# A change to a kernel

A Trainium2 kernel in raw Bass. Each change is traced through the code before it is run; then its result is given, and at the end why.

## The inputs

From the reference program:

~~~python
kernel_name = 'mk_xattn_seq_d1_seqx_r4_860e7f'
~~~

The reference program's inputs, by name, type and shape:

~~~text
x: float32 [8, 256, 320]
ctx_2048: float32 [8, 120, 512]
fside_Bx4x4_0: float32 [8, 4, 4]
L0_xattn_w_q: float32 [320, 320]
L0_xattn_w_k: float32 [512, 320]
L0_xattn_w_v: float32 [512, 320]
L0_xattn_w_k_ip: float32 [512, 320]
L0_xattn_w_v_ip: float32 [512, 320]
L0_xattn_w_out: float32 [320, 320]
L0_xattn_b_out: float32 [320]
~~~

## The kernel

This version passes the check below. Parts that the changes do not touch are left out, as marked.

~~~python
import itertools
from contextlib import ExitStack
import concourse.bass as bass
from concourse import mybir
F32 = mybir.dt.float32
F32R = mybir.dt.float32r
ALU = mybir.AluOpType
ACT = mybir.ActivationFunctionType
X = mybir.AxisListType.X
P = 128
B, S, D, C = 8, 256, 320, 512
H, DH = 20, 16
TEXT, IP = 112, 8
KEYS = TEXT + IP
BOX = IP // 2
GRID = 16
PAIRS = H // 2
QT = S // P
CC = C // P
XC = 3
DP = XC * P
GROUP = 4
GROUPS = H // GROUP
HPC = P // DH
SCALE = float(DH) ** -0.5
NEG = -10000.0 / SCALE
STACK = 3 * 32
SHIFT = 4
XG = 0
YG = XG + 1
SECOND = YG + QT
LOWER = SECOND + 1
SHIFT_ROWS = LOWER + 1
SMALL = SHIFT_ROWS + 2
IDENT = SMALL
SUM_COLS = IDENT + P
BLOCK = SUM_COLS + 3 * 32
CONSTS = BLOCK + DP
# ... lines 39 to 60 left out
def build(nc, xT, x, ctxT, ctx_ipT, bbox, wq, wk, wv, wk_ip, wv_ip, w_out, b_out, consts, out):
    ctx = ExitStack()
    with ctx:
        def sb(name, shape, dt=F32):
            return ctx.enter_context(nc.sbuf_tensor(name, shape, dt))
        def sem(name):
            return ctx.enter_context(nc.semaphore(name))
        k_dram = nc.dram_tensor("k_dram", (2, PAIRS, 2, DH, B, KEYS), F32, kind="Internal").ap()
        vip_dram = nc.dram_tensor("vip_dram", (IP, B, DP), F32, kind="Internal").ap()
        q_dram = nc.dram_tensor("q_dram", (2, 2, DP // 32, 32, S), F32, kind="Internal").ap()
# ... lines 71 to 80 left out
        cip_h, cip_l = (sb(n, [P, CC, P], F32R) for n in ("cip_h", "cip_l"))
        key_w = sb("key_w", [P, 4, CC * DP], F32R)
        wk_h, wk_l, wkip_h, wkip_l = (key_w[:, n].rearrange("p (j n) -> p j n", j=CC) for n in range(4))
        key_w_flat = key_w[:].rearrange("p s n -> p (s n)")
        wq_h, wq_l = (sb(n, [P, XC, DP], F32R) for n in ("wq_h", "wq_l"))
        wv_h, wv_l = (sb(n, [P, CC, D], F32R) for n in ("wv_h", "wv_l"))
        wo_h, wo_l = (sb(n, [P, XC, D], F32R) for n in ("wo_h", "wo_l"))
        late = sb("late", [P, 2 * XC * B * KEYS])
        ot, oi, on = (late[:, n * XC * S:(n + 1) * XC * S].rearrange("p (c n) -> p c n", c=XC) for n in range(3))
        at_x = 3 * XC * S
        x_res, y = (late[:, at_x + n * QT * D:at_x + (n + 1) * QT * D].rearrange("p (t n) -> p t n", t=QT)
                    for n in range(2))
        rz = late[:, at_x + 2 * QT * D:at_x + 2 * QT * D + 2 * S].rearrange("p (k n) -> p k n", k=2)
        kc = late[:].bitcast(F32R).rearrange("p (s m b n) -> p s m b n", s=2, m=XC, b=B)
        kc_h, kc_l = ([kc[:, n, m] for m in range(XC)] for n in range(2))
        half_keys = [slice(half * B // 2 * TEXT, (half + 1) * B // 2 * TEXT) for half in range(2)]
        box = sb("box", [P, B, BOX, 4])
        inside = sb("inside", [P, QT, B, BOX])
        some = sb("some", [P, QT, B])
        mask = sb("mask", [P, QT, B, IP])
        bias = sb("bias", [P, D])
        x_raw = sb("x_raw", [P, XC, S])
        wq_raw, wv_raw = sb("wq_raw", [P, XC, DP]), sb("wv_raw", [P, CC, D])
        x_h, x_l = (sb(n, [P, XC, S], F32R) for n in ("x_h", "x_l"))
        q_h, q_l = (sb(n, [P, XC, S], F32R) for n in ("q_h", "q_l"))
        qs = [sb("qs0", [P, PAIRS, S], F32R),
              key_w_flat[:, 2 * CC * DP:2 * CC * DP + PAIRS * S].rearrange("p (a n) -> p a n", a=PAIRS)]
        ks = [sb("ks0", [P, PAIRS, 2, KEYS], F32R),
              key_w_flat[:, 0:PAIRS * 2 * KEYS].rearrange("p (a s n) -> p a s n", a=PAIRS, s=2)]
        v = [sb(f"v{k}", [TEXT, H, 32]) for k in range(2)]
        negmax = sb("negmax", [P, QT, 2, PAIRS])
        shift = sb("shift", [64, S], F32R)
        shift_h, shift_l = shift[0:H], shift[32:32 + H]
        ips = sb("ips", [P, QT, H, IP])
        ipd = sb("ipd", [P, QT, H, IP])
        ipe = sb("ipe", [P, QT, H, IP])
        ipm = sb("ipm", [P, QT, H])
        ipz = sb("ipz", [P, QT, H])
        ipr = sb("ipr", [P, QT, H])
        ipp = sb("ipp", [P, QT, XC * HPC, IP])
        pip = sb("pip", [P, XC, S], F32R)
        vipn = sb("vipn", [B * IP, DP])
        vm = sb("vm", [P, DP])
        vr = [sb(f"vr{k}", [P, DP]) for k in range(2)]
        vip_h, vip_l = (sb(n, [P, DP], F32R) for n in ("vip_h", "vip_l"))
        on_h, on_l = (ctx_hl[:, 1, n * XC * S:(n + 1) * XC * S].rearrange("p (c n) -> p c n", c=XC) for n in range(2))
        log_z = sb("log_z", [P, 2, S])
        xb = sb("xb", [P, QT, D])
        bank = [ctx.enter_context(nc.psum_tensor(f"bank{i}", [P, 512], F32)) for i in range(8)]
# ... lines 130 to 133 left out
        oz_bank = bank[4:6]
        spare = bank[6:8]
        v_bank = bank[2:6]
        wk_ctx_in = [sem(f"wk_ctx_in{j}") for j in range(CC)]
        kip_in, vip_w_in, wq_in, wv_in, wo_in = (sem(n) for n in ("kip_in", "vip_w_in", "wq_in", "wv_in", "wo_in"))
        con_in, bias_in = sem("con_in"), sem("bias_in")
        x_in, xres_in, grid_in, box_in = (sem(n) for n in ("x_in", "xres_in", "grid_in", "box_in"))
        vr_in = [sem(f"vr_in{k}") for k in range(2)]
        ks_in, qs_in = ([sem(f"{n}{part}") for part in range(2)] for n in ("ks_in", "qs_in"))
        high, low, late_high = (sem(n) for n in ("high", "low", "late_high"))
        wv_low, vip_low, wo_low = (sem(n) for n in ("wv_low", "vip_low", "wo_low"))
        ctx_in = sem("ctx_in")
        zeroed, ones_set, mask_ready, mask_step = (sem(n) for n in ("zeroed", "ones_set", "mask_ready", "mask_step"))
        k_ready, kh_done, kl_done, k_stored = (sem(n) for n in ("k_ready", "kh_done", "kl_done", "k_stored"))
        vipn_ready, vipn_done, vipn_stored = (sem(n) for n in ("vipn_ready", "vipn_done", "vipn_stored"))
        xh_done, xl_done = sem("xh_done"), sem("xl_done")
        q_ready, qh_done, ql_done, q_stored = (sem(n) for n in ("q_ready", "qh_done", "ql_done", "q_stored"))
        va_ready, va_done, v_done = sem("va_ready"), sem("va_done"), sem("v_done")
        a_ready, a_max, a_used = sem("a_ready"), sem("a_max"), sem("a_used")
        shift_ready, sh_done, sl_done, shift_in = (sem(n) for n in ("shift_ready", "sh_done", "sl_done", "shift_in"))
        ipm_done, ipd_done, ipe_done, ipz_done, ipr_done, ipp_done = (
            sem(n) for n in ("ipm_done", "ipd_done", "ipe_done", "ipz_done", "ipr_done", "ipp_done"))
        ipt_ready, pih_done, pil_done = sem("ipt_ready"), sem("pih_done"), sem("pil_done")
        vm_done, viph_done, vip_done = sem("vm_done"), sem("viph_done"), sem("vip_done")
        oip_ready, oi_done = sem("oip_ready"), sem("oi_done")
        b_ready, p_done, z_ready, oz_ready = (sem(n) for n in ("b_ready", "p_done", "z_ready", "oz_ready"))
        log_done, seed_done, zr_done, rz_done = (sem(n) for n in ("log_done", "seed_done", "zr_done", "rz_done"))
        ot_done, on_done, onh_done, onl_done = (sem(n) for n in ("ot_done", "on_done", "onh_done", "onl_done"))
        out_ready, xb_done, y_done, y_stored = (sem(n) for n in ("out_ready", "xb_done", "y_done", "y_stored"))
        splits = []
        for j in range(CC):
            splits.append((wk_ctx_in[j], 32, wk_h[:, j, :], wk_l[:, j, :], w_raw[:, 0, j, :]))
            splits.append((wk_ctx_in[j], 32, *(t[:, j, half_keys[0]] for t in (ctx_h, ctx_l, ctx_raw))))
        FIRST_SPLIT = len(splits)
        splits.append((kip_in, 32, cip_h[:], cip_l[:], cip_raw[:]))
        splits.append((kip_in, 32, wkip_h[:], wkip_l[:], w_raw[:, 1]))
        KIP_SPLIT = len(splits)
        splits.append((wq_in, 16, wq_h[:], wq_l[:], wq_raw[:]))
        Q_SPLIT = len(splits)
        splits.append((ctx_in, 16, *(t[:, :, half_keys[1]] for t in (ctx_h, ctx_l, ctx_raw))))
        K_SPLIT = len(splits)
        wo_raw, wvip_raw = w_raw[:, 0, 0:XC, 0:D], w_raw[:, 1]
        wvip_h, wvip_l = wkip_h, wkip_l
        EARLY = 6
        pair_parts = (slice(0, EARLY), slice(EARLY, PAIRS))
        late_splits = [(wv_in, wv_h[:], wv_l[:], wv_raw[:]), (vip_w_in, wvip_h[:], wvip_l[:], wvip_raw),
                       (wo_in, wo_h[:], wo_l[:], wo_raw)]
        def chunk_heads(c):
            if c < 2:
                return [(j, 4 * c + j, ab, ab) for ab in range(2) for j in range(4)]
            return [(j, 8 + j // 2, j % 2, 2) for j in range(4)]
        def exists(b):
            return not isinstance(b, int) or 0 <= b < B
        def b_banks(b):
            return b_bank if exists(b + 1) else b_bank + a_bank
        def sums_apart(b, c):
            return not exists(b + 1) and c > 0
        def sums(b, k, c):
            return a_bank[c - 1][:, 0:S] if sums_apart(b, c) else oz_bank[(k + c) % 2][:, S:2 * S]
        def ip_bank(b, k, part):
            return oz_bank[(k + part) % 2] if exists(b + 2) else spare[part]
        def every_step(engine, step):
            for b in range(B):
                step(b, b % 2)
        block = ctx.enter_context(nc.Block())
        @block.sync
        def _(sp):
# ... lines 201 to 206 left out
            sp.dma_start(x_raw[:], xT[0]).then_inc(x_in, 16)
            sp.dma_start(wq_raw[:], wq).then_inc(wq_in, 16)
            sp.dma_start(ctx_raw[:, :, half_keys[1]], ctxT[:, :, half_keys[1]]).then_inc(ctx_in, 16)
            sp.dma_start(wv_raw[:], wv).then_inc(wv_in, 16)
            sp.dma_start(box[:].rearrange("p b m c -> p (b m c)"), bbox.partition_broadcast(P)).then_inc(box_in, 16)
            sp.dma_start(con[:, SMALL:], consts[:, SMALL:]).then_inc(con_in, 16)
            sp.wait_ge(high, KIP_SPLIT)
            sp.wait_ge(low, KIP_SPLIT)
            sp.dma_start(wvip_raw, wv_ip).then_inc(vip_w_in, 16)
            sp.dma_start(wo_raw, w_out).then_inc(wo_in, 16)
            sp.dma_start(bias[:], b_out.partition_broadcast(P)).then_inc(bias_in, 16)
            def keys(c, k, blk, part):
                pairs = pair_parts[part]
                for ab in range(2):
                    r = 32 * blk + DH * ab
                    sp.dma_start(ks[k][r:r + DH, pairs, ab, :].bitcast(F32),
                                 k_dram[blk % 2, pairs, ab, :, c, :].rearrange("p d n -> d p n")).then_inc(ks_in[part], 16)
            def store_queries(c, k):
                if c >= 2:
                    for part in range(2):
                        sp.wait_ge(qs_in[part], 16 * 3 * (c - 1))
                for part, (done, tile) in enumerate(((qh_done, q_h), (ql_done, q_l))):
                    sp.wait_ge(done, 2 * (c + 1))
                    sp.dma_start(q_dram[k, part].rearrange("(m j) r n -> (j r) m n", m=XC),
                                 tile[:].bitcast(F32)).then_inc(q_stored, 16)
            def queries(c, k, part):
                sp.wait_ge(q_stored, 16 * 2 * (c + 1))
                pairs = pair_parts[part]
                for blk, low_half in enumerate((0, 0, 1)):
                    sp.dma_start(qs[k][32 * blk:32 * blk + 32, pairs, :].bitcast(F32),
                                 q_dram[k, low_half, pairs].rearrange("a r n -> r a n")).then_inc(qs_in[part], 16)
            def shifts(c, k):
                for r, done, rows in ((STACK, sh_done, shift_h), (STACK + 2, sl_done, shift_l)):
                    sp.wait_ge(done, c + 1)
                    sp.dma_start(qs[k][r:r + 2, :, :].bitcast(F32), rows.bitcast(F32)).then_inc(shift_in, 16)
            def store(b):
                sp.wait_ge(y_done, QT * (b + 1))
                sp.dma_start(out[b].rearrange("(t p) d -> p t d", p=P), y[:]).then_inc(y_stored, 16)
            def residual(b):
                if not (isinstance(b, int) and b == 0):
                    sp.wait_ge(xb_done, b)
                sp.dma_start(x_res[:], x[b].rearrange("(t p) d -> p t d", p=P)).then_inc(xres_in, 16)
            def load_x(c):
                sp.wait_ge(xl_done, c)
                sp.wait_ge(xh_done, c)
                sp.dma_start(x_raw[:], xT[c]).then_inc(x_in, 16)
            def load_vr(c, k):
                if c > 1:
                    sp.wait_ge(vm_done, c - 1)
                for n in range(2):
                    sp.dma_start(vr[k][64 * n:64 * n + 64],
                                 vip_dram[:, c].unsqueeze(0).to_broadcast([HPC, IP, DP])).then_inc(vr_in[k], 16)
            def step(b, k):
                if exists(b - 1) and exists(b + 3):
# ... lines 261 to 279 left out
                if exists(b - 1):
                    store(b - 1)
            load_x(1)
            def store_keys(half):
                sp.wait_ge(kh_done, 4 + XC * half)
                sp.wait_ge(kl_done, 4 + XC * half)
                own = slice(half * B // 2, (half + 1) * B // 2)
                for part in range(2):
                    rows = k_dram[part].rearrange("p a d b n -> (p a d) b n")[0:2 * P, own]
                    sp.dma_start(rows.rearrange("(m r) b n -> r m (b n)", m=2),
                                 kc[:, part, 0:2, own].bitcast(F32).rearrange("p m b n -> p m (b n)")).then_inc(k_stored, 16)
                for part in range(2):
                    sp.dma_start(k_dram[part].rearrange("p a d b n -> (p a d) b n")[2 * P:D, own],
                                 kc[0:D - 2 * P, part, 2, own].bitcast(F32)).then_inc(k_stored, 16)
            store_keys(0)
            store_queries(0, 0)
            sp.wait_ge(zeroed, 4)
            sp.wait_ge(k_stored, 16 * 4)
            for part in range(2):
                for blk in range(3):
                    keys(0, 0, blk, part)
                queries(0, 0, part)
            load_x(2)
            sp.wait_ge(vipn_done, 1)
            sp.dma_start(vip_dram.rearrange("k b n -> (k b) n"), vipn[:]).then_inc(vipn_stored, 16)
            sp.wait_ge(zeroed, 5)
            for part in range(2):
                sp.wait_ge(ks_in[part], 16 * 6)
                for blk in range(3):
                    keys(1, 1, blk, part)
            store_queries(1, 1)
            store_keys(1)
            for part in range(2):
                sp.wait_ge(qs_in[part], 16 * 3)
                queries(1, 1, part)
            sp.wait_ge(vipn_stored, 16)
            load_vr(0, 0)
            load_vr(1, 1)
            shifts(0, 0)
            load_x(3)
            sp.wait_ge(k_stored, 16 * 8)
# ... lines 321 to 324 left out
        def _(pe):
            def three(out_ap, products, start=True, stop=True):
                for n, (lhsT, rhs) in enumerate(products):
                    mm = pe.matmul(out_ap, lhsT, rhs, start=start and n == 0, stop=stop and n == len(products) - 1)
                return mm
            def image_keys():
                pe.wait_ge(high, KIP_SPLIT)
                pe.wait_ge(low, KIP_SPLIT)
                for m in range(XC):
                    mm = three(ip_key_bank[:, 64 * m:64 * m + 64],
                               [(w[:, j, m * P:(m + 1) * P], t[:, j, 0:B * IP]) for j in range(CC)
                                for w, t in ((wkip_h, cip_h), (wkip_h, cip_l), (wkip_l, cip_h))])
                mm.then_inc(k_ready, 1)
            def project_k(half):
                for j in range(CC):
                    if half == 0:
                        pe.wait_ge(high, 2 * j + 2)
                        pe.wait_ge(low, 2 * j + 2)
                    for m in range(XC):
                        w_hi, w_lo = (w[:, j, m * P:(m + 1) * P] for w in (wk_h, wk_l))
                        n = half_keys[half]
                        mm = three(bank[2 * m + half][:, 0:448],
                                   [(w_hi, ctx_h[:, j, n]), (w_hi, ctx_l[:, j, n]), (w_lo, ctx_h[:, j, n])],
                                   start=j == 0, stop=j == CC - 1)
                        if j == CC - 1:
                            mm.then_inc(k_ready, 1)
            def image_values():
                pe.wait_ge(late_high, 2)
                pe.wait_ge(vip_low, 1)
                three(spare[1][:, 0:DP],
                      [(t[:, j, :], w[:, j, :]) for j in range(CC)
                       for t, w in ((cip_h, wvip_h), (cip_h, wvip_l), (cip_l, wvip_h))]).then_inc(vipn_ready, 1)
            def project_q(c):
                pe.wait_ge(xh_done, c + 1)
                pe.wait_ge(xl_done, c + 1)
                for m in range(XC):
                    cols = slice(m * P, (m + 1) * P)
                    prods = [(w[:, j, cols], t[:, j, :]) for j in range(2)
                             for w, t in ((wq_h, x_h), (wq_h, x_l), (wq_l, x_h))]
                    prods += [(wq_h[:, 2, cols], x_l[:, 2, :]), (wq_l[:, 2, cols], x_l[:, 2, :])]
                    mm = three(spare[m // 2][:, S * (m % 2):S * (m % 2) + S], prods)
                    if m:
                        mm.then_inc(q_ready, 1)
            def project_v(b):
                if b >= 4:
                    pe.wait_ge(va_done, b - 3)
                n = slice(b * TEXT, (b + 1) * TEXT)
                three(v_bank[b % 4][0:TEXT, 0:D],
                      [(t[:, j, n], w[:, j, :]) for j in range(CC)
                       for t, w in ((ctx_h, wv_h), (ctx_h, wv_l), (ctx_l, wv_h))]).then_inc(va_ready, 1)
            def a_free(c, n):
                if n in (0, EARLY):
                    pe.wait_ge(qs_in[n // EARLY], 16 * 3 * (c + 1))
                    pe.wait_ge(ks_in[n // EARLY], 16 * 6 * (c + 1))
                if n >= 2 or not (isinstance(c, int) and c == 0):
                    pe.wait_ge(a_used, 2 * GROUPS * c + n - 1)
            def mul_a(k, n):
                t, g = n % QT, n // QT
                for p in range(2):
                    mm = pe.matmul(a_bank[n % 2][:, 2 * KEYS * p:2 * KEYS * (p + 1)],
                                   qs[k][0:STACK, 2 * g + p, t * P:(t + 1) * P],
                                   ks[k][0:STACK, 2 * g + p, :, :].rearrange("p a n -> p (a n)"),
                                   start=True, stop=True)
                mm.then_inc(a_ready, 1)
            def score_a(c, k, n):
                a_free(c, n)
                mul_a(k, n)
            def transpose_max(c):
                pe.wait_ge(a_used, 2 * GROUPS * c + 2 * GROUPS - 1)
                pe.wait_ge(a_max, 2 * GROUPS * (c + 1))
                for t in range(QT):
                    mm = pe.transpose(max_bank[0:H, t * P:(t + 1) * P], negmax[:, t].rearrange("p a n -> p (a n)"), ident)
                mm.then_inc(shift_ready, 1)
            def b_free(b, p):
                if p == 0:
                    pe.wait_ge(shift_in, 32 * (b + 1))
                    pe.wait_ge(ones_set, 4 if b else 2)
                banks = b_banks(b)
                if p >= len(banks):
                    pe.wait_ge(p_done, PAIRS * b + p + 1 - len(banks))
                elif p < 2 and not (isinstance(b, int) and b == 0):
                    pe.wait_ge(p_done, PAIRS * b + p - 1)
            def mul_b(b, k, p):
                banks = b_banks(b)
                for ab in range(2):
                    mm = pe.matmul(banks[p % len(banks)][0:TEXT, S * ab:S * ab + S],
                                   ks[k][0:STACK + SHIFT, p, ab, 0:TEXT],
                                   qs[k][0:STACK + SHIFT, p, :], start=True, stop=True)
                mm.then_inc(b_ready, 1)
            def score_b(b, k, p):
                b_free(b, p)
                mul_b(b, k, p)
            def transpose_ip(b, k, part):
                if part == 0:
                    pe.wait_ge(con_in, 16)
                    pe.wait_ge(ipp_done, b + 1)
                for c in (2,) if part == 0 else (0, 1):
                    for t in range(QT):
                        at = S * (c % 2) + t * P
                        mm = pe.transpose(ip_bank(b, k, part)[0:HPC * IP, at:at + P],
                                          ipp[:, t, HPC * c:HPC * (c + 1), :].rearrange("p h n -> p (h n)"), ident)
                mm.then_inc(ipt_ready, 1)
            def image_out(b, part):
                if part == 0:
                    pe.wait_ge(pih_done, 2 * (b + 1))
                    pe.wait_ge(pil_done, 2 * (b + 1))
                    pe.wait_ge(vip_done, b + 1)
                for c in (0, 1) if part == 0 else (2,):
                    cols = slice(c * P, (c + 1) * P)
                    mm = three(spare[1 - part][:, S * (c % 2):S * (c % 2) + S],
                               [(w[:, cols], pip[:, c, :]) for w in (vip_h, vip_l)])
                mm.then_inc(oip_ready, 1)
            def text_out(b, k, c):
                pe.wait_ge(p_done, PAIRS * b + (4, 8, 10)[c])
# ... lines 439 to 449 left out
                if sums_apart(b, c):
                    mm.then_inc(oz_ready, 1)
            def text_sums(b, k, c):
                apart = sums_apart(b, c)
                if apart:
                    pe.wait_ge(p_done, PAIRS * b + (4, 8, 10)[c])
                heads = chunk_heads(c)
                for n, (j, p, ab, cols) in enumerate(heads):
                    mm = pe.matmul(sums(b, k, c)[32 * j:32 * j + 32, :],
                                   con[0:TEXT, SUM_COLS + 32 * cols:SUM_COLS + 32 * cols + 32],
                                   probs[:, p, S * ab:S * ab + S],
                                   start=apart and n < 4, stop=n >= len(heads) - 4, skip_group_check=True)
                mm.then_inc(z_ready if apart else oz_ready, 1)
            def project_out(b, t, chunks=range(XC)):
                q = slice(t * P, (t + 1) * P)
                for j in chunks:
                    if t == 0:
                        pe.wait_ge(onh_done, XC * b + j + 1)
                        pe.wait_ge(onl_done, XC * b + j + 1)
                    prods = (((on_h, wo_h), (on_h, wo_l), (on_l, wo_h)) if j < XC - 1 else
                             ((on_l, wo_h), (on_l, wo_l)))
                    mm = three(spare[t][:, 0:D], [(o[:, j, q], w[:, j, :]) for o, w in prods],
                               start=j == 0, stop=j == XC - 1)
                if j == XC - 1:
                    mm.then_inc(out_ready, 1)
            def step(b, k):
                c = b + 1
# ... lines 477 to 482 left out
                def more_a(n):
                    for _ in range(n):
                        score_a(c, 1 - k, a.pop(0))
                def both(p):
                    n = a.pop(0)
                    a_free(c, n)
                    b_free(b, p)
                    mul_a(1 - k, n)
                    mul_b(b, k, p)
# ... lines 492 to 534 left out
                if exists(b + 2):
                    pe.wait_ge(ql_done, 2 * (b + 3))
                image_out(b, 0)
                both(7)
# ... lines 539 to 570 left out
            image_keys()
            pe.wait_ge(high, Q_SPLIT)
            pe.wait_ge(low, Q_SPLIT)
            project_q(0)
            pe.wait_ge(high, K_SPLIT)
            pe.wait_ge(low, K_SPLIT)
            pe.wait_ge(kl_done, 4)
            project_k(1)
            pe.wait_ge(ql_done, 2)
            image_values()
            pe.wait_ge(late_high, 1)
# ... lines 582 to 588 left out
            for n in range(2, 2 * GROUPS):
                score_a(0, 0, n)
                if n % 2 and n < 9:
                    project_v((n - 1) // 2)
            pe.wait_ge(ql_done, 4)
            transpose_max(0)
            for b in range(4, B):
# ... lines 596 to 605 left out
        def _(act):
            copy = nc.scalar.copy
            nc.scalar.preload_act_table_set("natural_log_exp_and_others")
            def split(n):
                loaded, count, hi, _, raw = splits[n]
                act.wait_ge(loaded, count)
                copy(hi, raw).then_inc(high, 1)
            def split_x(c):
                act.wait_ge(x_in, 16 * (c + 1))
                copy(x_h[:, 0:2, :], x_raw[:, 0:2, :])
                nc.scalar.mul(x_h[:, 2, :], x_raw[:, 2, :], con[:, LOWER:LOWER + 1]).then_inc(xh_done, 1)
            def high_keys(m, half):
                n = XC * half + half + m + 1
                act.wait_ge(k_ready, n)
                copy(kc_h[m][:, 4 * half:4 * half + 4, 0:TEXT],
                     bank[2 * m + half][:, 0:448].rearrange("p (b n) -> p b n", b=4)).then_inc(kh_done, 1)
            def high_image_keys():
                act.wait_ge(k_ready, XC + 1)
                for m in range(XC):
                    ins = copy(kc_h[m][:, :, TEXT:KEYS],
                               ip_key_bank[:, 64 * m:64 * m + 64].rearrange("p (n b) -> p b n", b=B))
                ins.then_inc(kh_done, 1)
            def late_split(n):
                loaded, hi, _, raw = late_splits[n]
                act.wait_ge(loaded, 16)
                copy(hi, raw).then_inc(late_high, 1)
            for n in range(KIP_SPLIT):
                split(n)
            act.wait_ge(grid_in, 16)
            split_x(0)
            split(Q_SPLIT - 1)
            def high_q(c, part):
                act.wait_ge(q_ready, 2 * c + part + 1)
                if part == 0 and not (isinstance(c, int) and c == 0):
                    act.wait_ge(q_stored, 32 * c)
                if part == 0:
                    copy(q_h[:, 0:2, :], spare[0][:].rearrange("p (m n) -> p m n", m=2)).then_inc(qh_done, 1)
                else:
                    copy(q_h[:, 2, :], spare[1][:, 0:S]).then_inc(qh_done, 1)
            def values(c, k):
                if not (isinstance(c, int) and c < 2):
                    act.wait_ge(oz_ready, XC * (c - 1))
                src = v_all[:, c]
                copy(v[k][:, 0:16:2, 0:DH], src[:, 0:16:2, :])
                copy(v[k][:, 1:16:2, DH:32], src[:, 1:16:2, :])
                copy(v[k][:, 16:H, 0:DH], src[:, 16:H, :])
                copy(v[k][:, 16:H, DH:32], src[:, 16:H, :]).then_inc(v_done, 1)
            def high_shift(c):
                act.wait_ge(shift_ready, c + 1)
                if c:
                    act.wait_ge(shift_in, 32 * c)
                copy(shift_h, max_bank[0:H, 0:S]).then_inc(sh_done, 1)
            def image_exp(c):
                act.wait_ge(ipd_done, c + 1)
                if not (isinstance(c, int) and c == 0):
                    act.wait_ge(ipp_done, c)
                nc.scalar.activation(ipe[:], ipd[:], ACT.Exp, scale=SCALE).then_inc(ipe_done, 1)
            def probabilities(b, p):
                act.wait_ge(b_ready, PAIRS * b + p + 1)
                if p in (0, 4, 8) and not (isinstance(b, int) and b == 0):
                    act.wait_ge(oz_ready, XC * (b - 1) + p // 4 + 1)
                nc.scalar.activation(probs[:, p, :], b_banks(b)[p % len(b_banks(b))][0:TEXT, :], ACT.Exp,
                                     scale=SCALE).then_inc(p_done, 1)
            def high_ip(b, k, part):
                act.wait_ge(ipt_ready, 2 * b + part + 1)
                if part == 0:
                    if not (isinstance(b, int) and b == 0):
                        act.wait_ge(oip_ready, 2 * b)
                    copy(pip[0:64, 2, :], ip_bank(b, k, 0)[0:64, 0:S]).then_inc(pih_done, 1)
                else:
                    copy(pip[0:64, 0:2, :],
                         ip_bank(b, k, 1)[0:64, :].rearrange("p (m n) -> p m n", m=2)).then_inc(pih_done, 1)
            def image_part(b, part):
                act.wait_ge(oip_ready, 2 * b + part + 1)
                if part == 0:
                    if not (isinstance(b, int) and b == 0):
                        act.wait_ge(on_done, XC * b)
                    copy(oi[:, 0:2, :], spare[1][:].rearrange("p (m n) -> p m n", m=2)).then_inc(oi_done, 1)
                else:
                    copy(oi[:, 2, :], spare[0][:, 0:S]).then_inc(oi_done, 1)
            def high_out(b, c):
                act.wait_ge(on_done, XC * b + c + 1)
                if c == 0 and not (isinstance(b, int) and b == 0):
                    act.wait_ge(out_ready, QT * b)
                if c < 2:
                    copy(on_h[:, c, :], on[:, c, :]).then_inc(onh_done, 1)
                else:
                    nc.scalar.mul(on_h[:, c, :], on[:, c, :], con[:, SECOND:SECOND + 1]).then_inc(onh_done, 1)
# ... lines 694 to 706 left out
            def step(b, k):
# ... lines 708 to 730 left out
                if exists(b + 3):
                    act.wait_ge(q_ready, 2 * (b + 3))
                    split_x(b + 3)
                probabilities(b, 4)
# ... lines 735 to 768 left out
            def copy_v(b):
                act.wait_ge(va_ready, b + 1)
                copy(v_all[:, b], v_bank[b % 4][0:TEXT, 0:D].rearrange("p (h d) -> p h d", h=H)).then_inc(va_done, 1)
            for m in range(XC):
                high_keys(m, 0)
# ... lines 774 to 782 left out
            late_split(2)
            act.wait_ge(vipn_ready, 1)
            copy(vipn[:], spare[1][0:B * IP, 0:DP]).then_inc(vipn_done, 1)
            copy_v(0)
            high_q(1, 0)
            high_q(1, 1)
            act.wait_ge(q_ready, 4)
            split_x(2)
            for b in range(1, 4):
                copy_v(b)
            high_shift(0)
            image_exp(0)
            for b in range(4, B):
                copy_v(b)
            act.wait_ge(va_done, B)
            act.wait_ge(zeroed, 4)
            values(0, 0)
            every_step(act, step)
        @block.vector
        def _(dve):
            sub = lambda o, a, b: nc.vector.tensor_tensor(o, a, b, ALU.subtract)
            def split(n):
                _, _, hi, lo, raw = splits[n]
                dve.wait_ge(high, n + 1)
                sub(lo, raw, hi).then_inc(low, 1)
            def low_keys(m, half):
                n = XC * half + half + m + 1
                b4 = slice(4 * half, 4 * half + 4)
                dve.wait_ge(kh_done, n)
                sub(kc_l[m][:, b4, 0:TEXT], bank[2 * m + half][:, 0:448].rearrange("p (b n) -> p b n", b=4),
                    kc_h[m][:, b4, 0:TEXT]).then_inc(kl_done, 1)
            def low_image_keys():
                dve.wait_ge(kh_done, XC + 1)
                for m in range(XC):
                    ins = sub(kc_l[m][:, :, TEXT:KEYS], ip_key_bank[:, 64 * m:64 * m + 64].rearrange("p (n b) -> p b n", b=B),
                              kc_h[m][:, :, TEXT:KEYS])
                ins.then_inc(kl_done, 1)
            dve_steps = itertools.count(1)
            def box_mask(t):
                def chained(ins):
                    ins.then_inc(mask_step, 1)
                    dve.wait_ge(mask_step, next(dve_steps))
                dve.wait_ge(grid_in, 16)
                dve.wait_ge(box_in, 16)
                xg, yg = con[:, XG:XG + 1], con[:, YG + t:YG + t + 1]
                o = inside[:, t]
                chained(nc.vector.tensor_scalar(o, box[:, :, :, 0], xg, None, ALU.is_le))
                chained(nc.vector.scalar_tensor_tensor(o, box[:, :, :, 1], yg, o, ALU.is_le, ALU.mult))
                chained(nc.vector.scalar_tensor_tensor(o, box[:, :, :, 2], xg, o, ALU.is_ge, ALU.mult))
                chained(nc.vector.scalar_tensor_tensor(o, box[:, :, :, 3], yg, o, ALU.is_ge, ALU.mult))
                chained(nc.vector.tensor_reduce(some[:, t], o, X, ALU.max))
                nc.vector.tensor_scalar(mask[:, t, :, 0:BOX], some[:, t].unsqueeze(2).to_broadcast([P, B, BOX]),
                                        NEG, None, ALU.mult)
                nc.vector.tensor_scalar(mask[:, t, :, BOX:IP], o, -NEG, NEG, ALU.mult, ALU.add).then_inc(mask_ready, 1)
            for n in range(KIP_SPLIT):
                split(n)
            split(Q_SPLIT - 1)
            for m in range(XC):
                low_keys(m, 0)
            low_image_keys()
            split(K_SPLIT - 1)
            def low_q(c, part):
                dve.wait_ge(qh_done, 2 * c + part + 1)
                if part == 0:
                    sub(q_l[:, 0:2, :], spare[0][:].rearrange("p (m n) -> p m n", m=2), q_h[:, 0:2, :]).then_inc(ql_done, 1)
                else:
                    sub(q_l[:, 2, :], spare[1][:, 0:S], q_h[:, 2, :]).then_inc(ql_done, 1)
            low_q(0, 0)
            low_q(0, 1)
            dve.wait_ge(late_high, 1)
            sub(wv_l[:], wv_raw[:], wv_h[:]).then_inc(wv_low, 1)
            for t in range(QT):
                box_mask(t)
            def read_a(c, n):
                t, g = n % QT, n // QT
                heads = slice(GROUP * g, GROUP * (g + 1))
                dve.wait_ge(a_ready, 2 * GROUPS * c + n + 1)
                if n == 0 and not (isinstance(c, int) and c == 0):
                    dve.wait_ge(shift_ready, c)
                    dve.wait_ge(ipd_done, c)
                s = a_bank[n % 2][:, 0:GROUP * KEYS].rearrange("p (h n) -> p h n", h=GROUP)
                nc.vector.tensor_reduce(negmax[:, t, :, 2 * g:2 * g + 2].rearrange("p a q -> p q a"),
                                        s[:, :, 0:TEXT].rearrange("p (q a) n -> p q a n", a=2), X, ALU.max,
                                        negate=True).then_inc(a_max, 1)
                nc.vector.tensor_tensor(ips[:, t, heads, :], s[:, :, TEXT:KEYS],
                                        mask[:, t, c, :].unsqueeze(1).to_broadcast([P, GROUP, IP]),
                                        ALU.add).then_inc(a_used, 1)
            def image_max(c):
                dve.wait_ge(a_used, 2 * GROUPS * (c + 1))
                nc.vector.tensor_reduce(ipm[:], ips[:], X, ALU.max).then_inc(ipm_done, 1)
            def low_shift(c):
                dve.wait_ge(sh_done, c + 1)
                if c:
                    dve.wait_ge(shift_in, 32 * c)
                sub(shift_l, max_bank[0:H, 0:S], shift_h).then_inc(sl_done, 1)
            def image_sum(c):
                dve.wait_ge(ipe_done, c + 1)
                nc.vector.tensor_reduce(ipz[:], ipe[:], X, ALU.add).then_inc(ipz_done, 1)
                dve.wait_ge(ipz_done, c + 1)
                if not (isinstance(c, int) and c == 0):
                    dve.wait_ge(ipp_done, c)
                nc.vector.reciprocal(ipr[:], ipz[:]).then_inc(ipr_done, 1)
            def low_ip(b, k, part):
                dve.wait_ge(pih_done, 2 * b + part + 1)
                if part == 0:
                    sub(pip[64:P, 2, :], ip_bank(b, k, 0)[0:64, 0:S], pip[0:64, 2, :]).then_inc(pil_done, 1)
                else:
                    sub(pip[64:P, 0:2, :], ip_bank(b, k, 1)[0:64, :].rearrange("p (m n) -> p m n", m=2),
                        pip[0:64, 0:2, :]).then_inc(pil_done, 1)
            def normalise(b, k, c):
                dve.wait_ge(seed_done, XC * b + c + 1)
                r, turn = XC * b + c, (k + c) % 2
                z = sums(b, k, c)
                nc.vector.tensor_tensor(z, z, rz[:, turn, :], ALU.mult).then_inc(zr_done, 1)
                dve.wait_ge(zr_done, r + 1)
                nc.vector.scalar_tensor_tensor(rz[:, turn, :], z, -2.0, rz[:, turn, :],
                                               ALU.add, ALU.mult).then_inc(rz_done, 1)
                dve.wait_ge(rz_done, r + 1)
                if c == 0 and not (isinstance(b, int) and b == 0):
                    dve.wait_ge(on_done, XC * b)
                dve.wait_ge(oz_ready, r + 1)
                nc.vector.scalar_tensor_tensor(ot[:, c, :], oz_bank[turn][:, 0:S], -1.0, rz[:, turn, :],
                                               ALU.mult, ALU.mult).then_inc(ot_done, 1)
            def add_image(b, c):
                dve.wait_ge(ot_done, XC * b + c + 1)
                dve.wait_ge(oi_done, 2 * b + 1 + c // 2)
                nc.vector.tensor_tensor(on[:, c, :], ot[:, c, :], oi[:, c, :], ALU.add).then_inc(on_done, 1)
            def low_out(b, c):
                dve.wait_ge(onh_done, XC * b + c + 1)
                sub(on_l[:, c, :], on[:, c, :], on_h[:, c, :]).then_inc(onl_done, 1)
            def last_chunk_out(b):
                dve.wait_ge(onh_done, XC * (b + 1))
                if not (isinstance(b, int) and b == 0):
                    dve.wait_ge(out_ready, QT * b)
                sub(on_l[:, 2, :], on[:, 2, :], on_h[:, 2, :]).then_inc(onl_done, 1)
            def add_residual(b, t):
                dve.wait_ge(out_ready, QT * b + t + 1)
                if t == 0:
                    dve.wait_ge(xb_done, b + 1)
                    if not (isinstance(b, int) and b == 0):
                        dve.wait_ge(y_stored, 16 * b)
                nc.vector.tensor_tensor(y[:, t, :], spare[t][:, 0:D], xb[:, t, :], ALU.add).then_inc(y_done, 1)
            def step(b, k):
                c = b + 1
                reads = [n for n in range(2 * GROUPS) if exists(c)]
                def some_a(n):
                    for _ in range(n):
                        if reads:
                            read_a(c, reads.pop(0))
# ... lines 932 to 952 left out
                    add_residual(b - 1, 1)
                normalise(b, k, 0)
                if exists(c):
                    image_sum(c)
                    normalise(b, k, 1)
                    normalise(b, k, 2)
                else:
                    normalise(b, k, 1)
                    add_image(b, 0)
                    add_image(b, 1)
                    low_out(b, 0)
                    low_out(b, 1)
                    normalise(b, k, 2)
                    add_image(b, 2)
            def ones(k):
                dve.wait_ge(zeroed, k + 4)
                for ab in range(2):
                    nc.vector.tensor_copy(
                        ks[k][STACK:STACK + SHIFT, :, ab, :],
                        con[STACK:STACK + SHIFT, SHIFT_ROWS + ab:SHIFT_ROWS + ab + 1].unsqueeze(2)
                        .to_broadcast([SHIFT, PAIRS, KEYS])).then_inc(ones_set, 1)
            for m in range(XC):
                low_keys(m, 1)
            dve.wait_ge(mask_ready, QT)
            for n in range(4):
                read_a(0, n)
            low_q(1, 0)
            low_q(1, 1)
            for n in range(4, 2 * GROUPS):
                read_a(0, n)
            image_max(0)
            low_shift(0)
            image_sum(0)
            ones(0)
            ones(1)
            every_step(dve, step)
            last_chunk_out(B - 1)
            add_residual(B - 1, 0)
            add_residual(B - 1, 1)
        @block.gpsimd
        def _(pool):
            sub = lambda o, a, b: nc.gpsimd.tensor_tensor(o, a, b, ALU.subtract)
            for tile in (v[0], v[1], ipp, ks[0]):
                nc.gpsimd.memset(tile[:].bitcast(F32) if tile is ks[0] else tile[:], 0.0).then_inc(zeroed, 1)
            def split_x(c):
                pool.wait_ge(xh_done, c + 1)
                sub(x_l[:], x_raw[:], x_h[:]).then_inc(xl_done, 1)
            def image_values(c):
                pool.wait_ge(vr_in[c % 2], 32 * (c // 2 + 1))
                if not (isinstance(c, int) and c == 0):
                    pool.wait_ge(vip_done, c)
                nc.gpsimd.tensor_tensor(vm[:], vr[c % 2][:], con[:, BLOCK:BLOCK + DP], ALU.mult).then_inc(vm_done, 1)
                if not (isinstance(c, int) and c == 0):
                    pool.wait_ge(oip_ready, 2 * c)
                pool.wait_ge(vm_done, c + 1)
                nc.gpsimd.tensor_tensor(vip_h[:], vm[:], con[:, BLOCK:BLOCK + DP], ALU.mult).then_inc(viph_done, 1)
                pool.wait_ge(viph_done, c + 1)
                sub(vip_l[:], vm[:], vip_h[:]).then_inc(vip_done, 1)
            def image_shift(c):
                pool.wait_ge(ipm_done, c + 1)
                if not (isinstance(c, int) and c == 0):
                    pool.wait_ge(ipe_done, c)
                nc.gpsimd.tensor_tensor(ipd[:], ips[:], ipm[:].unsqueeze(3).to_broadcast([P, QT, H, IP]),
                                        ALU.subtract).then_inc(ipd_done, 1)
            def image_norm(c):
                pool.wait_ge(ipr_done, c + 1)
                if not (isinstance(c, int) and c == 0):
                    pool.wait_ge(ipt_ready, 2 * c)
                nc.gpsimd.tensor_tensor(ipp[:, :, 0:H, :], ipe[:], ipr[:].unsqueeze(3).to_broadcast([P, QT, H, IP]),
                                        ALU.mult).then_inc(ipp_done, 1)
            def residual(b):
                pool.wait_ge(xres_in, 16 * (b + 1))
                if not (isinstance(b, int) and b == 0):
                    pool.wait_ge(y_done, QT * b)
                else:
                    pool.wait_ge(bias_in, 16)
                nc.gpsimd.tensor_tensor(xb[:], x_res[:], bias[:].unsqueeze(1).to_broadcast([P, QT, D]),
                                        ALU.add).then_inc(xb_done, 1)
            def output(b, c):
                pool.wait_ge(ot_done, XC * b + c + 1)
                pool.wait_ge(oi_done, 2 * b + 1 + c // 2)
                if c == 0 and not (isinstance(b, int) and b == 0):
                    pool.wait_ge(onl_done, XC * b)
                nc.gpsimd.tensor_tensor(on[:, c, :], ot[:, c, :], oi[:, c, :], ALU.add).then_inc(on_done, 1)
                if c < 2:
                    pool.wait_ge(onh_done, XC * b + c + 1)
                    sub(on_l[:, c, :], on[:, c, :], on_h[:, c, :]).then_inc(onl_done, 1)
            def last_chunk_out(b):
                pool.wait_ge(onh_done, XC * (b + 1))
                if not (isinstance(b, int) and b == 0):
                    pool.wait_ge(out_ready, QT * b)
                sub(on_l[:, 2, :], on[:, 2, :], on_h[:, 2, :]).then_inc(onl_done, 1)
            def step(b, k):
                if exists(b - 1) and exists(b + 1):
# ... lines 1047 to 1059 left out
            pool.wait_ge(late_high, 2)
            sub(wvip_l[:], wvip_raw, wvip_h[:]).then_inc(vip_low, 1)
            split_x(1)
            pool.wait_ge(k_ready, 7)
            nc.gpsimd.memset(ks[1][:].bitcast(F32), 0.0).then_inc(zeroed, 1)
            pool.wait_ge(late_high, 3)
            sub(wo_l[:], wo_raw, wo_h[:]).then_inc(wo_low, 1)
            image_shift(0)
            split_x(2)
# ... lines 1069 to 1071 left out
def kernel(x, ctx_2048, fside_Bx4x4_0, L0_xattn_w_q, L0_xattn_w_k, L0_xattn_w_v, L0_xattn_w_k_ip,
# ... lines 1073 to 1079 left out
    def by_chunk(rows):
        return np.ascontiguousarray(rows.reshape(-1, P, rows.shape[1]).transpose(1, 0, 2))
    def padded(w):
        return np.pad(w, ((0, 0), (0, DP - D)))
# ... lines 1084 to 1086 left out
    arrays = {
# ... lines 1088 to 1090 left out
        "ctx_ipT": by_chunk(np.tile(ctx_all[:, TEXT:].transpose(2, 1, 0).reshape(C, IP * B), (1, 2))),
# ... lines 1092 to 1103 left out
    for name, a in arrays.items():
        arrays[name] = a = np.ascontiguousarray(a)
        args.append(nc.dram_tensor(name, a.shape, mybir.dt.from_np(a.dtype), kind="ExternalInput").ap())
    args.append(nc.dram_tensor("out", (B, S, D), F32, kind="ExternalOutput").ap())
# ... lines 1108 to 1111 left out
~~~

## The check

Each version is built for the chip and then run in the instruction-level simulator with its race detector on. The run must end, and the outputs must be finite and agree with the reference within bounds. A version can fail by a data race, a semaphore race, a deadlock, NaN or inf, wrong values, a read of memory that it has not written, or a refusal by the build. The simulator fills memory that was never written with NaN and refuses most reads of bytes that still belong to an earlier tile.

## Change 1, to the kernel above

~~~diff
--- before.py
+++ after.py
@@ -103,6 +103,8 @@
         wq_raw, wv_raw = sb("wq_raw", [P, XC, DP]), sb("wv_raw", [P, CC, D])
         x_h, x_l = (sb(n, [P, XC, S], F32R) for n in ("x_h", "x_l"))
         q_h, q_l = (sb(n, [P, XC, S], F32R) for n in ("q_h", "q_l"))
+        REST = D - 2 * P
+        q_rest = sb("q_rest", [REST, S])
         qs = [sb("qs0", [P, PAIRS, S], F32R),
               key_w_flat[:, 2 * CC * DP:2 * CC * DP + PAIRS * S].rearrange("p (a n) -> p a n", a=PAIRS)]
         ks = [sb("ks0", [P, PAIRS, 2, KEYS], F32R),
@@ -148,6 +150,7 @@
         vipn_ready, vipn_done, vipn_stored = (sem(n) for n in ("vipn_ready", "vipn_done", "vipn_stored"))
         xh_done, xl_done = sem("xh_done"), sem("xl_done")
         q_ready, qh_done, ql_done, q_stored = (sem(n) for n in ("q_ready", "qh_done", "ql_done", "q_stored"))
+        qr_done, wq_side, pad_zeroed = sem("qr_done"), sem("wq_side"), sem("pad_zeroed")
         va_ready, va_done, v_done = sem("va_ready"), sem("va_done"), sem("v_done")
         a_ready, a_max, a_used = sem("a_ready"), sem("a_max"), sem("a_used")
         shift_ready, sh_done, sl_done, shift_in = (sem(n) for n in ("shift_ready", "sh_done", "sl_done", "shift_in"))
@@ -292,6 +295,7 @@
                     sp.dma_start(k_dram[part].rearrange("p a d b n -> (p a d) b n")[2 * P:D, own],
                                  kc[0:D - 2 * P, part, 2, own].bitcast(F32)).then_inc(k_stored, 16)
             store_keys(0)
+            sp.wait_ge(pad_zeroed, 2)
             store_queries(0, 0)
             sp.wait_ge(zeroed, 4)
             sp.wait_ge(k_stored, 16 * 4)
@@ -357,14 +361,18 @@
             def project_q(c):
                 pe.wait_ge(xh_done, c + 1)
                 pe.wait_ge(xl_done, c + 1)
-                for m in range(XC):
+                for m in range(2):
                     cols = slice(m * P, (m + 1) * P)
                     prods = [(w[:, j, cols], t[:, j, :]) for j in range(2)
                              for w, t in ((wq_h, x_h), (wq_h, x_l), (wq_l, x_h))]
                     prods += [(wq_h[:, 2, cols], x_l[:, 2, :]), (wq_l[:, 2, cols], x_l[:, 2, :])]
-                    mm = three(spare[m // 2][:, S * (m % 2):S * (m % 2) + S], prods)
-                    if m:
-                        mm.then_inc(q_ready, 1)
+                    mm = three(spare[0][:, S * m:S * m + S], prods)
+                mm.then_inc(q_ready, 1)
+                pe.wait_ge(wq_side, 1)
+                cols = slice(2 * P, DP)
+                prods = [(wq_h[:, j, cols], t[:, j, :]) for j in range(2) for t in (x_h, x_l)]
+                mm = three(spare[1][:, 0:S], prods + [(wq_h[:, 2, cols], x_l[:, 2, :])])
+                mm.then_inc(q_ready, 1)
             def project_v(b):
                 if b >= 4:
                     pe.wait_ge(va_done, b - 3)
@@ -641,7 +649,7 @@
                 if part == 0:
                     copy(q_h[:, 0:2, :], spare[0][:].rearrange("p (m n) -> p m n", m=2)).then_inc(qh_done, 1)
                 else:
-                    copy(q_h[:, 2, :], spare[1][:, 0:S]).then_inc(qh_done, 1)
+                    copy(q_h[0:REST, 2, :], spare[1][0:REST, 0:S]).then_inc(qh_done, 1)
             def values(c, k):
                 if not (isinstance(c, int) and c < 2):
                     act.wait_ge(oz_ready, XC * (c - 1))
@@ -801,6 +809,8 @@
         @block.vector
         def _(dve):
             sub = lambda o, a, b: nc.vector.tensor_tensor(o, a, b, ALU.subtract)
+            for tile in (q_h, q_l):
+                nc.vector.memset(tile[REST:P, 2, :].bitcast(F32), 0.0).then_inc(pad_zeroed, 1)
             def split(n):
                 _, _, hi, lo, raw = splits[n]
                 dve.wait_ge(high, n + 1)
@@ -837,6 +847,9 @@
             for n in range(KIP_SPLIT):
                 split(n)
             split(Q_SPLIT - 1)
+            dve.wait_ge(low, Q_SPLIT)
+            side = slice(2 * P, 2 * P + REST)
+            sub(wq_h[:, :, 2 * P + REST:], wq_raw[:, :, side], wq_h[:, :, side]).then_inc(wq_side, 1)
             for m in range(XC):
                 low_keys(m, 0)
             low_image_keys()
@@ -846,7 +859,9 @@
                 if part == 0:
                     sub(q_l[:, 0:2, :], spare[0][:].rearrange("p (m n) -> p m n", m=2), q_h[:, 0:2, :]).then_inc(ql_done, 1)
                 else:
-                    sub(q_l[:, 2, :], spare[1][:, 0:S], q_h[:, 2, :]).then_inc(ql_done, 1)
+                    sub(q_rest[:], spare[1][0:REST, 0:S], q_h[0:REST, 2, :]).then_inc(qr_done, 1)
+                    dve.wait_ge(qr_done, c + 1)
+                    nc.vector.tensor_tensor(q_l[0:REST, 2, :], spare[1][REST:P, 0:S], q_rest[:], ALU.add).then_inc(ql_done, 1)
             low_q(0, 0)
             low_q(0, 1)
             dve.wait_ge(late_high, 1)
~~~

### Trace

1. Hunks in order.
   - `q_rest` is added, [64, 256] F32, with REST = 320 − 256 = 64.
   - Semaphores `qr_done`, `wq_side` and `pad_zeroed` are added.
   - SP waits `pad_zeroed` 2 before `store_queries(0, 0)`.
   - `project_q` forms chunks 0 and 1 as before in spare[0]. Chunk 2, in spare[1], uses only `wq_h` columns 256:384, after `wq_side` 1.
   - ACT `high_q` part 1 copies only rows 0:64.
   - DVE first memsets rows 64:128 of chunk 2 in `q_h` and `q_l`.
   - DVE writes `wq_h[:, :, 320:]` after the Q split.
   - `low_q` part 1 becomes two instructions through `q_rest`.

2. Space and names. `q_rest` costs 256 × 4 = 1024 bytes per partition. Some allocations lie in left-out lines, so the total cannot be formed. The three new names are defined in `build` before the blocks use them. The printed semaphore list is around a hundred, below the 256 on the core that the Trainium skill's overview gives, of which some are reserved.

3. Is the new arithmetic the same projection? The side write puts raw − high of columns 256:320 into columns 320:384, 64 wide on both sides, for all three j. For j = 0, 1 the products are `wq_h` with `x_h` and `x_l`. Output rows 0:64 hold wh·(xh+xl) and rows 64:128 hold wl·(xh+xl).
   For j = 2 the old code used `x_l[:, 2]` with both `wq_h` and `wq_l`, and no `x_h`. That slice thus already carries both parts of x, stacked by the LOWER mask. One product with the widened `wq_h` gives the wh term below and the wl term above. Rows 0:64 plus rows 64:128 give the old sum plus wl·xl terms for j = 0, 1, which are tiny. The value holds.

4. Who writes `wq_h` 320:384 before PE reads it? ACT copies the full `wq_h` and increments `high`. DVE's split waits `high` n+1, so the side write follows the ACT write. The split also reads all of `wq_h` to form `wq_l`; `dve.wait_ge(low, Q_SPLIT)` closes the WAR against it. DVE alone increments `low`, and the K split's increment comes later in its stream.
   PE reads these columns after `pe.wait_ge(wq_side, 1)`. Its chunk 0 and 1 matmuls may overlap the side write, but they read columns 0:256 of each j, which are disjoint bytes. The later `project_q(1..7)` find `wq_side` at 1 and nothing rewrites it.

5. Does the `wq_side` wait close a cycle? DVE reaches the side write after KIP_SPLIT splits and the Q split. These need ACT's `high`, which needs input DMAs, `grid_in` and `x_in`, none of them behind `project_q(0)`. DVE's next work, `low_keys`, comes after the increment. No cycle arises there.

6. `q_ready` counts. Old: increments at m = 1 and m = 2. New: one after the loop on the m = 1 matmul, one after chunk 2. For c = 0 that is 1, 2; for c = 3 it is 7, 8; for c = 7 it is 15, 16. ACT waits 2c + part + 1, which agrees. `split_x` of the following x waits the full pair, and the Trainium skill's TensorE page states that matmuls complete in program order, so the last increment covers all reads of `x_h` and `x_l`.

7. PSUM flags: in spare[0] m = 0 finishes its group before m = 1 starts with `start`, so clearing the bits loses no partial sum. spare[1] holds one group of five products, with start on the first and stop on the last.

8. Pad rows. `store_queries` still sends all 128 rows of each chunk. Are rows 64:128 of chunk 2 written? DVE's two memsets write them and SP waits `pad_zeroed` 2 before the first store; later stores follow on the same stream. ACT and DVE afterwards write only rows 0:64 there. Reading back, `queries` takes pairs 0:10 of the 12 DRAM groups, so pad data never reaches `qs`. This place is settled.

9. `low_q` part 1, c = 0. DVE waits `qh_done` 2, subtracts `q_h[0:64, 2]` from spare[1][0:64] into `q_rest`, and increments `qr_done` to 1. It waits 1, then adds spare[1][64:128] and `q_rest` into `q_l[0:64, 2]` and increments `ql_done` to 2. The RAW through `q_rest` has its own wait, which the Trainium skill's VectorE page requires even on one engine. At c = 7 the wait is 8 after eight increments.

10. Is the add's placement legal? Its inputs start at partition 64 in PSUM and 0 in SBUF, its output at 0 in SBUF. Only one tensor input is in PSUM. The skill's compiler check and hang rule compare two SBUF inputs; there is one here. All shapes are [64, 256]. The side sub has two SBUF inputs, both at partition 0. The memsets start at partition 64. All F32R outputs come from engine arithmetic or zeros.

11. Could PE overwrite spare[1] while the new second read runs? `ql_done` is incremented by that second read, and the first finished before it through `qr_done`. `image_values` follows `pe.wait_ge(ql_done, 2)`; PE waits `ql_done` 4 before `transpose_max(0)`; in steps `ql_done` 2(b+3) precedes `image_out(b, 0)`. ACT's read of the bank precedes DVE's through `qh_done`, so the two engines do not meet in it.

12. WAR on `q_rest`. At c = 1 its write waits `qh_done` 4, which needs `q_ready` 4 from PE after PE passed `ql_done` 2. The c = 0 add has therefore completed. For c = 3, PE passed `ql_done` 6 in step 0. For `q_l` and `q_h`, `high_q` part 0 waits `q_stored` 32c, part 1 comes later on ACT behind that wait, and DVE follows through `qh_done`.

13. Weighing. No fault was found in order, counts, operands or values. The riskiest new access is the in-place write into `wq_h` columns 320:384, closed by `dve.wait_ge(low, Q_SPLIT)` and `pe.wait_ge(wq_side, 1)`; next is the cross-partition add, closed by `dve.wait_ge(qr_done, c + 1)`. What remains is the 1 KiB of space in a total that cannot be formed. The forecast is that the version passes.

Verdict before the run: it passes the check (chance of passing: 85 in 100).

### Result

The version passed the check. It also gave the right result on a Trainium2 chip.

## Why change 1 passed

A near version failed with a data race:

~~~text
RaceCondition: Serialization hazard (Pool instruction with Q7 core 4 writing SBUF partitions 64-79 then Pool instruction with Q7 core 0 writing SBUF partitions 64-79): the earlier instruction is Pool instruction #8 and engine Pool is only synchronized with Pool instructions through #4 when the current instruction issues; two Q7 cores both reading, or both writing, the same 16 SBUF partitions at the same time can corrupt data and hang the Pool engine (seen on trn2 hardware). Make the Pool engine wait for the earlier instruction's completion before it issues the current one.
Earlier instruction:
[cut]
~~~

From that version to this one (the hunks that bear on the fault; 6 others are left out):

~~~diff
--- before.py
+++ after.py
@@ -809,4 +810,6 @@
         def _(dve):
             sub = lambda o, a, b: nc.vector.tensor_tensor(o, a, b, ALU.subtract)
+            for tile in (q_h, q_l):
+                nc.vector.memset(tile[REST:P, 2, :].bitcast(F32), 0.0).then_inc(pad_zeroed, 1)
             def split(n):
                 _, _, hi, lo, raw = splits[n]
@@ -1006,6 +1010,4 @@
             for tile in (v[0], v[1], ipp, ks[0]):
                 nc.gpsimd.memset(tile[:].bitcast(F32) if tile is ks[0] else tile[:], 0.0).then_inc(zeroed, 1)
-            for tile in (q_h, q_l):
-                nc.gpsimd.memset(tile[REST:P, 2, :].bitcast(F32), 0.0).then_inc(zeroed, 1)
             def split_x(c):
                 pool.wait_ge(xh_done, c + 1)
~~~

The place most likely to break was the zeroing of the pad rows, `tile[REST:P, 2, :]` of `q_h` and `q_l`, which start at partition 64. This version zeroes them on the Vector engine with `nc.vector.memset(...)`, counted by `pad_zeroed`, and SP waits for 2 before `store_queries(0, 0)`.

The near version did the same memsets on Pool, straight after the memsets of `v[0]`, `v[1]`, `ipp` and `ks[0]`, with no wait between. Q7 cores are counted from an operand's start partition. A memset starting at 0 therefore gives partitions 64-79 to core 4, and one starting at 64 gives them to core 0. That is the message's pair of writers. The instructions are cut from the message, so the pair is likely the `ks[0]` memset, then the `q_h` one. The deciding rule is the message's: two cores must not write the same 16 partitions at once without a completion wait. In the passing kernel every printed Pool operand starts at partition 0, so each core keeps its own partitions.

The 6 other hunks between the two versions are left out, and no run isolates them: not run.

The trace in hindsight. Steps 4, 8 and 9 carried the forecast: the `wq_h` rewrite is ordered by `low` 11 and `wq_side` 1, the pad rows are written before SP's first store, and `q_rest` has its own wait. Recounted: KIP_SPLIT is 10 and Q_SPLIT 11; pad rows 64:128 of chunk 2 are DRAM groups 10 and 11, outside pairs 0:10. Steps 11 and 12 rest partly on left-out PE lines for where the later `project_q` calls stand. The pass settles the space doubt of steps 2 and 13. The trace noted that the memsets start at 64, but did not weigh why the engine that runs them matters.

To carry over. When a memset of a partition slice is added, check its engine: on Pool, a start partition different from that of an unfinished earlier Pool instruction can put two Q7 cores on the same 16 partitions where the partitions of the two overlap, unless a completion wait separates them.
